# A change to a kernel

A Trainium2 kernel in raw Bass for eight cores. Each change is traced through the code before it is run; then its result is given, and at the end why.

## The inputs

The reference program's inputs, by name, type and shape, before any split over the cores:

~~~text
x: float32 [4, 256, 256]
ctx_1024: float32 [4, 256, 128]
fside_BxSx2_0: float32 [4, 256, 2]
L0_xattn_Wq: float32 [128, 128]
L0_xattn_bq: float32 [128]
L0_xattn_Wk: float32 [128, 128]
L0_xattn_bk: float32 [128]
L0_ffn_gate_weight: float32 [8, 256]
L0_ffn_gate_up_weights: float32 [8, 352, 256]
L0_ffn_down_weights: float32 [8, 256, 176]
L0_ffn_shared_gate_up: float32 [704, 256]
L0_ffn_shared_down: float32 [256, 352]
L1_xattn_Wq: float32 [256, 256]
L1_xattn_Wkv: float32 [128, 512]
L1_xattn_Wout: float32 [256, 256]
L1_xattn_bout: float32 [256]
L1_ffn_gate_w: float32 [256, 8]
L1_ffn_w1: float32 [8, 256, 128]
L1_ffn_b1: float32 [8, 128]
L1_ffn_w2: float32 [8, 128, 256]
L1_ffn_b2: float32 [8, 256]
L1_ffn_shared_w1: float32 [256, 256]
L1_ffn_shared_b1: float32 [256]
L1_ffn_shared_w2: float32 [256, 256]
L1_ffn_shared_b2: float32 [256]
~~~

## The kernel

This version passes the check below. Parts that the changes do not touch are left out, as marked.

~~~python
from contextlib import ExitStack
import concourse.bass as bass
from concourse import mybir
CORES = 8
P = 128
B, S, D = 4, 256, 256
C = 128
KT = S // P
DC = D // P
E = 8
R = E + 1
F0, FS0 = 176, 352
F1, FS1 = 128, 256
N0, N1 = E * F0 + FS0, E * F1 + FS1
NC0, NC1 = -(-N0 // P), N1 // P
SLAB = 3 * P
SLABS = [(lo, min(SLAB, N0 - lo)) for lo in range(0, N0, SLAB)]
H, HD = 32, 8
HALF = HD // 2
SLOT = 32
MAXROW = 3 * HD
HG = P // SLOT
G = H // HG
YE_PLACES = 4
SCALE = float(HD) ** -0.5
EPS = 1e-5
TWO_PI_HI, TWO_PI_LO = 6.28125, 0.0019353071795864769
ROUND = 12582912.0
PI_BELOW = 3.1415925
GUESS = float(0x5f3759df + (1 << 30) - (1 << 22))
LOWEST, LOWER = -3.0e38, -3.3e38
F32, F16, I32 = mybir.dt.float32, mybir.dt.float16, mybir.dt.int32
ALU = mybir.AluOpType
ACT = mybir.ActivationFunctionType
X = mybir.AxisListType.X
def columns(*parts):
    at, to = {}, 0
    for name, width in parts:
        at[name] = slice(to, to + width)
        to += width
    return at, to
CTX, CTX_W = columns(("ctxT", S), ("wqT", C), ("wkT", C), ("bq", 1), ("bk", 1))
TOK, TOK_W = columns(("x", D), ("ident", P), ("pos", 3 * HD), ("freq", 3 * HD), ("phase", 3 * HD),
                     ("gate0", DC * E), ("gate1", DC * E))
ATT, ATT_W = columns(("wkv", 2 * D), ("wq", DC * D), ("wout", DC * D), ("b1T", NC1))
def hid0(c):
    return min(P, N0 - c * P)
def segments(lo, n):
    edges = [(e, e * F0, (e + 1) * F0) for e in range(E)] + [(E, E * F0, N0)]
    return [(e, max(a, lo) - lo, min(z, lo + n) - lo) for e, a, z in edges if a < lo + n and z > lo]
def xattn_moe_kernel(nc, ctx_in, tok_in, att_in, hid0_in, down0_in, w1_in, w2_in, b2_in, bout_in, out):
    with ExitStack() as ctx:
        def sb(name, *shape, dt=F32):
            return ctx.enter_context(nc.sbuf_tensor(name, list(shape), dt))
        def sem(name):
            return ctx.enter_context(nc.semaphore(name))
        bank = ctx.enter_context(nc.psum_tensor("bank", [P, 8, 512], F32))
# ... lines 58 to 72 left out
        ident16, spare, spare_v = sb("ident16", P, P, dt=F16), sb("spare", P, 4), sb("spare_v", P, 1)
        xa, xb, xb_bout, xc = (sb(n, P, D) for n in ("xa", "xb", "xb_bout", "xc"))
        norms = "abqc"
        stats, mv, nhalf, newton, rstd, xn, xnT = ({s: sb(f"{n}_{s}", P, w) for s in norms} for n, w in
                                    (("stats", 6), ("mv", 2), ("nhalf", 1), ("newton", 1), ("rstd", 1), ("xn", D), ("xnT", D)))
        xnT_h, xnT_l = ({s: sb(f"{n}_{s}", P, D, dt=F16) for s in "bc"} for n in ("xnT_h", "xnT_l"))
        start, factor = sb("start", P, 1), {s: sb(f"factor_{s}", P, 1) for s in "bc"}
        half_factor, factor2 = sb("half_factor", P, 1), sb("factor2", P, 1)
        guess = {s: sb(f"guess_{s}", P, 1, dt=I32) for s in norms}
        lg, top8, top2, rest, picked, gate_f, comb = ([sb(f"{n}{i}", P, w) for i in range(2)] for n, w in
                                                  (("lg", E), ("top8", 8), ("top2", 8), ("rest", E), ("picked", E),
# ... lines 84 to 87 left out
        qT0, kT0 = sb("qT0", P, S), sb("kT0", P, S)
        nmax0, sum0, rec0 = sb("nmax0", P, KT), sb("sum0", P, KT), sb("rec0", P, KT)
        att, attT = sb("att", P, KT, S), sb("attT", P, KT, S)
        half, both, act0 = (sb(n, P, 2, SLAB) for n in ("half", "both", "act0"))
        act0T = sb("act0T", P, NC0, P)
        ang, turns, trig = (sb(n, P, 3 * HD) for n in ("ang", "turns", "trig"))
        k_s = sb("k_s", P, KT, D)
        turn_cos, turn_sin, turned = (sb(n, P, KT, D) for n in ("turn_cos", "turn_sin", "turned"))
        qa, ka = sb("qa", P, H, SLOT, dt=F16), sb("ka", P, KT, H, SLOT, dt=F16)
        va = sb("va", P, KT, H, SLOT)
        kaT = sb("kaT", P, G, S, dt=F16)
        kz = sb("kz", P, HG, G, S, dt=F16)
        qT1, qmT = sb("qT1", P, G, P, dt=F16), sb("qmT", P, G, P, dt=F16)
        WRING = 4
        weights_of, results_of = WRING * 2 * KT * P, G * P
        late_h, late_l = hid0_h[:].bitcast(F32), hid0_l[:].bitcast(F32)
        wT = late_h[:, 0:weights_of].rearrange("p (i j t q) -> p i j t q", i=WRING, j=2, t=KT)
        oT = late_h[:, weights_of:weights_of + results_of].rearrange("p (g q) -> p g q", q=P)
        orec = sb("orec", P, H)
        attn, attnT, y = (late_l[:, 2 * NC1 * P + i * D:2 * NC1 * P + (i + 1) * D] for i in range(3))
        q_s = late_l[:, 2 * NC1 * P + 3 * D:2 * NC1 * P + 3 * D + D // 2]
        attnT = attnT.rearrange("p (k q) -> p k q", k=DC)
        hid1 = late_h[:, 0:NC1 * P].rearrange("p (c t) -> p c t", t=P)
        y_odd = late_h[:, NC1 * P:NC1 * P + D]
        diag, row = (late_h[:, weights_of + results_of + i * P:weights_of + results_of + (i + 1) * P] for i in range(2))
        act1T, act1T_h, act1T_l = (a.rearrange("p (c t) -> p c t", t=P) for a in (
            late_l[:, 0:NC1 * P], hid0_l[:, 2 * NC1 * P:3 * NC1 * P], hid0_l[:, 3 * NC1 * P:4 * NC1 * P]))
        ctx_loaded, tok_loaded, att_loaded = sem("ctx_loaded"), sem("tok_loaded"), sem("att_loaded")
        slab_loaded = [sem(f"slab_loaded{i}") for i in range(len(SLABS))]
        down0_loaded, w1_loaded, w2_loaded, b2_loaded, bout_loaded = (
            sem(n) for n in ("down0_loaded", "w1_loaded", "w2_loaded", "b2_loaded", "bout_loaded"))
        out_stored = sem("out_stored")
        slots_set, ident16_ready, stir_set = sem("slots_set"), sem("ident16_ready"), sem("stir_set")
# ... lines 121 to 141 left out
        q1_psum, rstd_q_ready, q_ready, qT1_psum, qT1_ready, nat_psum, nmax_ready = (
            sem(n) for n in ("q1_psum", "rstd_q_ready", "q_ready", "qT1_psum", "qT1_ready", "nat_psum", "nmax_ready"))
        qa_ready = [sem(f"qa_ready{k}") for k in range(3)]
        qmT_psum, qmT_ready, lgT_psum, w_ready = (sem(n) for n in ("qmT_psum", "qmT_ready", "lgT_psum", "w_ready"))
# ... lines 146 to 153 left out
        ENERGY = [bank[:, 1, 0:S], bank[:, 2, 0:S]]
        ATT_T = [bank[:, 0, 0:S], bank[:, 3, 0:S]]
        XM = bank[:, 1, 0:D]
        XNT = {s: [bank[:, k, 0:P] for k in ks] for s, ks in (("a", (4, 7)), ("b", (7, 3)), ("q", (2, 0)), ("c", (5, 7)))}
        GATE = [bank[:, 7, 0:E], bank[:, 4, 0:E]]
        K1, V1 = (bank[:, k].rearrange("p (t d) -> p t d", t=KT) for k in (5, 6))
        Y0, Y1 = bank[:, 6, 0:D], bank[:, 5, 0:D]
        ATTN_T = [bank[:, 7, 0:P], bank[:, 4, 0:P]]
        COMB_T = bank[0:R, 7, 0:P]
        KEYS = [(groups, bank[:, k].bitcast(F16)[:, 0:len(groups) * S]) for groups, k in (
            (range(0, G // 4), 7), (range(G // 4, G // 2), 5), (range(G // 2, G), 3))]
        QUERIES = [(groups, bank[:, k, 0:len(groups) * HG * HD], bank[:, kT].bitcast(F16)[:, 0:len(groups) * P]) for groups, k, kT in (
            (range(0, G // 4), 6, 7), (range(G // 4, G // 2), 4, 5), (range(G // 2, G), 1, 6))]
        Q_HEADS = [slice(HG * groups[0], HG * (groups[-1] + 1)) for groups, *_ in QUERIES]
        QM_T = bank[:, 7].bitcast(F16)[:, 0:P]
        PIECES = ((range(0, G // 2), bank[:, 6], bank[:, 2]),
# ... lines 170 to 172 left out
        def gate0_place(s):
            return bank[:, 2 * (s % 2), 0:SLABS[s][1]]
        def up0_place(s):
            return bank[:, 2 * (s % 2) + 1, 0:SLABS[s][1]]
        def act0T_place(s):
            return bank[:, 4 + s % 2, 0:SLAB].rearrange("p (c t) -> p c t", t=P)
        def natural_place(g):
            return bank[:, 2 * (g % 2):2 * (g % 2) + 2].rearrange("p k (j s) -> p (k j) s", s=S)
        def logits_place(i):
            return bank[:, 4 + i % 2].rearrange("p (j t q) -> p j t q", j=2, t=KT)
        PIECES1 = [slice(lo, min(lo + 2, NC1)) for lo in (0, *range(1, NC1, 2))]
        PIECES1[0] = slice(0, 1)
        ROW = bank[:, 3, 0:P]
        def hid1_place(n):
            piece = PIECES1[n]
            return bank[:, (0, 1, 7, 5)[n % 4], 0:(piece.stop - piece.start) * P]
        def ye_place(e):
            return bank[:, 2 + e % YE_PLACES, 0:D]
        ORDER1 = list(range(E, NC1)) + list(range(E))
        def products(to, stationary, moving, first, last):
            (ah, al), (bh, bl) = stationary, moving
            nc.tensor.matmul(to, ah, bh, start=first, stop=False)
            nc.tensor.matmul(to, ah, bl, start=False, stop=False)
            return nc.tensor.matmul(to, al, bh, start=False, stop=last)
        def rotate(engine, link, n, src, factor, angles, heads, dst, high_also, ready):
            cols, pairs = slice(heads.start * HD, heads.stop * HD), 2 * (heads.stop - heads.start)
            co, si, to = (a[:, n, cols] for a in (turn_cos, turn_sin, turned))
            for dst_of, lo in ((co, 0), (si, HALF)):
                angle = angles[:, lo:lo + HALF].unsqueeze(1).to_broadcast([P, pairs, HALF])
                dst_of, src_of = (a.rearrange("p (h a) -> p h a", a=HALF) for a in (dst_of, src))
                if factor is None:
                    last = engine.tensor_tensor(dst_of, src_of, angle, ALU.mult)
                else:
                    last = engine.scalar_tensor_tensor(dst_of, src_of, factor, angle, ALU.mult, ALU.mult)
            link(last)
            cp, sp, tp = (a.rearrange("p (h i a) -> p h i a", i=2, a=HALF) for a in (co, si, to))
            whole = to.rearrange("p (h d) -> p h d", d=HD)
            parts = dst[:, heads, 0:MAXROW].rearrange("p h (k d) -> p h k d", d=HD)
            for first, second in ((parts[:, :, 0, 0:HALF], parts[:, :, 0, HALF:HD]), (tp[:, :, 0], tp[:, :, 1])):
                engine.tensor_tensor(first, cp[:, :, 0], sp[:, :, 1], ALU.subtract)
                last = engine.tensor_tensor(second, sp[:, :, 0], cp[:, :, 1], ALU.add)
            link(last)
            engine.tensor_copy(parts[:, :, high_also], whole)
            engine.tensor_tensor(parts[:, :, 3 - high_also], whole, parts[:, :, 0], ALU.subtract).then_inc(ready, 1)
        LOW_BY_DVE = ((3, 1), (4, 1))
        PIECES0 = [(s, k) for s in range(len(SLABS)) for k in range(DC)]
        def piece0(s, k):
            lo, n = SLABS[s]
            return slice(2 * (DC * lo + k * n), 2 * (DC * lo + (k + 1) * n))
        block = ctx.enter_context(nc.Block())
        @block.sync
        def _(sp):
            sp.dma_start(ctx_s[:], ctx_in).then_inc(ctx_loaded, 16)
            sp.dma_start(tok_s[:], tok_in).then_inc(tok_loaded, 16)
            sp.dma_start(att_s[:], att_in).then_inc(att_loaded, 16)
            for i, (lo, n) in enumerate(SLABS):
                part = slice(2 * DC * lo, 2 * DC * (lo + n))
                sp.dma_start(hid0_s[:, part], hid0_in[:, part]).then_inc(slab_loaded[i], 16)
            full = N0 // P
            sp.dma_start(down0_s[:, 0:full], down0_in[0:full * P].rearrange("(k p) n -> p k n", p=P)).then_inc(down0_loaded, 16)
            sp.dma_start(down0_s[0:hid0(full), full], down0_in[full * P:N0]).then_inc(down0_loaded, 16)
            sp.dma_start(bout_s[:], bout_in.partition_broadcast(P)).then_inc(bout_loaded, 16)
            sp.dma_start(w1_s[:], w1_in.rearrange("(k p) n -> p k n", p=P)).then_inc(w1_loaded, 16)
            sp.dma_start(w2_s[:], w2_in.rearrange("(k p) n -> p k n", p=P)).then_inc(w2_loaded, 16)
            sp.dma_start(b2_s[:], b2_in).then_inc(b2_loaded, 16)
            sp.wait_ge(slots_set, 2)
            for part, (groups, _) in enumerate(KEYS):
                sp.wait_ge(kaT_ready, part + 1)
                gs = slice(groups[0], groups[-1] + 1)
                for j in range(HG):
                    r = slice(SLOT * j, SLOT * (j + 1))
                    sp.dma_start(kz[r, j, gs], kaT[r, gs]).then_inc(kz_ready[part], 16)
            sp.wait_ge(y_ready, E + 1)
            sp.dma_start(out, y[:]).then_inc(out_stored, 16)
            sp.wait_ge(out_stored, 16)
        @block.gpsimd
        def _(pool):
            g = nc.gpsimd
            steps = [0]
            def link(ins):
                steps[0] += 1
                ins.then_inc(pool_step, 1)
                pool.wait_ge(pool_step, steps[0])
            g.memset(stir[:], 1.0).then_inc(stir_set, 1)
            for i in range(2):
                g.memset(top2[i][:], LOWEST)
            g.memset(spare[:], 0.0)
            g.memset(zero[:], 0.0).then_inc(zero_set, 1)
            g.memset(ones[:], 1.0).then_inc(ones_set, 1)
            g.memset(comb[1][:], 1.0)
            g.memset(qa[:, :, MAXROW:SLOT], 0.0)
            g.memset(ka[:, :, :, MAXROW + 1:SLOT], 0.0)
            g.memset(ka[:, :, :, MAXROW:MAXROW + 1], 1.0)
            g.memset(va[:, :, :, HD + 1:SLOT], 0.0)
            g.memset(va[:, :, :, HD:HD + 1], 1.0).then_inc(slots_set, 1)
            g.memset(kz[:].rearrange("p j g s -> p (j g s)").bitcast(F32), 0.0).then_inc(slots_set, 1)
            for s, k in PIECES0:
                if (s, k) not in LOW_BY_DVE:
                    part = piece0(s, k)
                    pool.wait_ge(hid0_high[s], k + 1)
                    g.tensor_tensor(hid0_l[:, part], hid0_s[:, part], hid0_h[:, part], ALU.subtract).then_inc(hid0_low[s], 1)
            pool.wait_ge(trig_ready, 1)
            pool.wait_ge(k_ready, 1)
            for t in range(KT):
                rotate(g, link, t, k_s[:, t], None, trig[:, (1 + t) * HD:(2 + t) * HD], slice(0, H), ka[:, t], 2, ka_ready)
            splits = [(w1_loaded, w1_low, *(w[:, k] for w in (w1_s, w1_h, w1_l))) for k in range(DC)]
            splits += [(w2_loaded, w2_low, *(w[:, c:c + NC1 // 2].rearrange("p c n -> p (c n)") for w in (w2_s, w2_h, w2_l)))
                       for c in (0, NC1 // 2)]
            def high_part(n):
                loaded, _, src, high, _ = splits[n]
                pool.wait_ge(loaded, 16)
                g.tensor_tensor(high, src, zero[:].to_broadcast(list(src.shape)), ALU.add).then_inc(w_high, 1)
            def low_part(n):
                _, low, src, high, rest_of = splits[n]
                pool.wait_ge(w_high, n + 1)
                g.tensor_tensor(rest_of, src, high, ALU.subtract).then_inc(low, 1)
            pool.wait_ge(zero_set, 1)
            high_part(0)
            pool.wait_ge(q_ready, 1)
            rotate(g, link, 0, q_s, None, trig[:, 0:HD], Q_HEADS[2], qa, 1, qa_ready[2])
            pool.wait_ge(bout_loaded, 16)
            pool.wait_ge(xb_ready, 1)
            g.tensor_tensor(xb_bout[:], xb[:], bout_s[:], ALU.add).then_inc(base_ready, 1)
            low_part(0)
            for n in range(1, len(splits)):
                high_part(n)
                low_part(n)
            for n, piece in enumerate(PIECES1):
                pool.wait_ge(act1T_high, n + 1)
                g.tensor_tensor(act1T_l[:, piece], act1T[:, piece], act1T_h[:, piece], ALU.subtract).then_inc(act1T_low, 1)
        @block.tensor
        def _(pe):
            mm, tr = nc.tensor.matmul, nc.tensor.transpose
            def stirred(k, times):
                for _ in range(times):
                    mm(bank[:, k, 0:512], stir[:, 0:P], stir[:], start=True, stop=True)
            def turn(s):
                pe.wait_ge(xn_ready[s], 1)
                for c in range(DC):
                    tr(XNT[s][c], xn[s][:, c * P:(c + 1) * P], ident).then_inc(xnT_psum[s], 1)
            def gate(s, layer):
                pe.wait_ge(xnT_ready[s], DC)
                for c in range(DC):
                    last = mm(GATE[layer], xnT[s][:, c * P:(c + 1) * P], gate_w[layer][:, c], start=(c == 0), stop=(c == DC - 1))
                last.then_inc(gate_psum[layer], 1)
            pe.wait_ge(stir_set, 1)
            stirred(1, 6)
            pe.wait_ge(ctx_loaded, 16)
            mm(Q0, wqT, ctxT, start=True, stop=True).then_inc(qk0_psum, 1)
            mm(K0, wkT, ctxT, start=True, stop=True).then_inc(qk0_psum, 1)
            stirred(1, 6)
            pe.wait_ge(q0_ready, 1)
            pe.wait_ge(k0_ready, 1)
            for t in range(KT):
                mm(ENERGY[t], qT0[:, t * P:(t + 1) * P], kT0[:], start=True, stop=True).then_inc(energy_psum, 1)
            turn("a")
            for t in range(KT):
# ... lines 330 to 343 left out
            def context_values(t):
                mm(V1[:, t], ctxT[:, t * P:(t + 1) * P], wkv[:, D:2 * D], start=True, stop=True).then_inc(v_psum, 1)
            def hidden0(s):
                if s >= 2:
# ... lines 348 to 363 left out
            def turn0(s):
                lo, n = SLABS[s]
                pe.wait_ge(act0_ready, s + 1)
                if s == 1:
                    pe.wait_ge(k_ready, 1)
                if s >= 2:
                    pe.wait_ge(act0T_ready, s - 1)
                for c in range(-(-n // P)):
                    m = min(P, n - c * P)
                    last = tr(act0T_place(s)[0:m, c], act0[:, s % 2, c * P:c * P + m], ident)
                last.then_inc(act0T_psum, 1)
            def down0(s):
                lo, n = SLABS[s]
                if s == 0:
                    pe.wait_ge(v_ready, 1)
                    pe.wait_ge(down0_loaded, 32)
                pe.wait_ge(act0T_ready, s + 1)
                for c in range(lo // P, -(-(lo + n) // P)):
                    m = hid0(c)
                    last = mm(Y0, act0T[0:m, c], down0_s[0:m, c], start=(c == 0), stop=(c == NC0 - 1))
                if s == len(SLABS) - 1:
                    last.then_inc(y0_psum, 1)
            def keys_turn(part):
                groups, place = KEYS[part]
                if part == 0:
                    pe.wait_ge(ka_ready, KT)
                    pe.wait_ge(ident16_ready, 1)
                    pe.wait_ge(comb_ready[0], 1)
                for n, g in enumerate(groups):
                    for t in range(KT):
                        last = tr(place[:, n * S + t * P:n * S + (t + 1) * P],
                                  ka[:, t, HG * g:HG * (g + 1)].rearrange("p h s -> p (h s)"), ident16[:])
                last.then_inc(kaT_psum, 1)
# ... lines 397 to 419 left out
            pe.wait_ge(xnT_ready["q"], DC)
            for (_, place, _), heads in zip(QUERIES, Q_HEADS):
                for c in range(DC):
                    last = mm(place, xnT["q"][:, c * P:(c + 1) * P], wq[:, c, HD * heads.start:HD * heads.stop], start=(c == 0), stop=(c == DC - 1))
                last.then_inc(q1_psum, 1)
            def queries_turn(k):
                groups, _, place = QUERIES[k]
                pe.wait_ge(qa_ready[k], 1)
                if k < 2:
                    pe.wait_ge(kaT_ready, k + 1)
                for n, g in enumerate(groups):
                    last = tr(place[:, n * P:(n + 1) * P], qa[:, HG * g:HG * (g + 1)].rearrange("p h s -> p (h s)"), ident16[:])
                last.then_inc(qT1_psum, 1)
            def natural(g):
                for k, (groups, *_) in enumerate(QUERIES):
                    if g == groups[0]:
                        pe.wait_ge(qT1_ready, k + 1)
                if g == 0:
                    pe.wait_ge(q_ready, 1)
                if g == 1:
                    pe.wait_ge(kaT_ready, 3)
                for part, (groups, _) in enumerate(KEYS):
                    if g == groups[0]:
                        pe.wait_ge(kz_ready[part], 16 * HG)
                if g >= 2:
                    pe.wait_ge(nmax_ready, g - 1)
                for k in range(HG // 2):
                    last = mm(natural_place(g)[:, 2 * k:2 * k + 2], qT1[:, g], kz[:, 2 * k:2 * k + 2, g], start=True, stop=True)
                last.then_inc(nat_psum, 1)
            def max_turn(g):
                pe.wait_ge(nmax_ready, g + 1)
                if g == 0:
                    pe.wait_ge(qT1_ready, 1)
                if g >= 1:
                    pe.wait_ge(qmT_ready, g)
                tr(QM_T, qa[:, HG * g:HG * (g + 1)].rearrange("p h s -> p (h s)"), ident16[:]).then_inc(qmT_psum, 1)
            def logits(i):
                g, k = i // 2, i % 2
                pe.wait_ge(qmT_ready, g + 1)
                if i == 1:
                    pe.wait_ge(qT1_ready, 2)
                if i >= 2:
                    pe.wait_ge(w_ready, i - 1)
                for j in range(2):
                    for t in range(KT):
                        last = mm(logits_place(i)[:, j, t], kz[:, 2 * k + j, g, t * P:(t + 1) * P], qmT[:, g], start=True, stop=True)
                last.then_inc(lgT_psum, 1)
            def values(g):
                piece = [n for n, (groups, *_) in enumerate(PIECES) if g in groups][0]
                groups, place, _ = PIECES[piece]
                if g == groups[0] and piece >= 1:
                    pe.wait_ge(nmax_ready, G - 1)
                if g == 0:
                    pe.wait_ge(qT1_ready, 3)
                pe.wait_ge(w_ready, 2 * g + 2)
                at = (g - groups[0]) * P
                for t in range(KT):
                    for j in range(HG):
                        r = slice(SLOT * j, SLOT * (j + 1))
                        last = mm(place[r, at:at + P], va[:, t, HG * g + j], wT[:, (2 * g + j // 2) % WRING, j % 2, t],
                                  start=(t == 0), stop=(t == KT - 1))
                last.then_inc(o_psum, 1)
            def back(piece, some):
                groups, _, place = PIECES[piece]
                pe.wait_ge(oT_ready[piece], 1)
                if piece == 0:
                    pe.wait_ge(nmax_ready, G)
                for g in some:
                    n = g - groups[0]
                    last = tr(place[:, n * P:(n + 1) * P], oT[:, g], ident)
                if some[-1] == groups[-1]:
                    last.then_inc(oback_psum, 1)
            def attn_turn(k):
                pe.wait_ge(attn_ready, (1, len(PIECES))[k])
                tr(ATTN_T[k], attn[:, k * P:(k + 1) * P], ident).then_inc(attnT_psum, 1)
            def project(k):
                pe.wait_ge(attnT_ready, k + 1)
                last = mm(Y1, attnT[:, k], wout[:, k], start=(k == 0), stop=(k == DC - 1))
                if k == DC - 1:
                    last.then_inc(y1_psum, 1)
            stirred(2, 5)
            queries_turn(0)
            stirred(2, 1)
            natural(0)
            natural(1)
            queries_turn(1)
            max_turn(0)
            queries_turn(2)
            natural(2)
            for g in range(G):
                logits(2 * g)
                if g + 1 < G:
                    max_turn(g + 1)
                logits(2 * g + 1)
                if g >= 1:
                    values(g - 1)
                if g + 3 < G:
                    natural(g + 3)
                if g == G - 2:
                    back(0, PIECES[0][0][:2])
            back(0, PIECES[0][0][2:])
            values(G - 1)
            back(1, PIECES[1][0])
            attn_turn(0)
            back(2, PIECES[2][0])
            project(0)
            attn_turn(1)
            project(1)
            def hidden1(n):
                if n == 0:
                    pe.wait_ge(w1_low, DC)
# ... lines 531 to 536 left out
                for i, c in enumerate(ORDER1[PIECES1[n]]):
                    for k in range(DC):
                        cols, rows = slice(c * P, (c + 1) * P), slice(k * P, (k + 1) * P)
                        last = products(hid1_place(n)[:, i * P:(i + 1) * P], (w1_h[:, k, cols], w1_l[:, k, cols]),
                                        (xnT_h["c"][:, rows], xnT_l["c"][:, rows]), k == 0, k == DC - 1)
                last.then_inc(hid1_psum, 1)
            def factor_row():
                pe.wait_ge(ones_set, 1)
                pe.wait_ge(diag_ready, 1)
                mm(ROW, ones[:], diag[:], start=True, stop=True).then_inc(row_psum, 1)
            def down1(i):
                c = ORDER1[i]
# ... lines 549 to 574 left out
            for i in range(NC1 - E, NC1):
                down1(i)
                if ORDER1[i] == 1:
                    pe.wait_ge(comb_ready[1], 1)
                    tr(COMB_T, comb[1][:], ident).then_inc(combT_psum, 1)
                if ORDER1[i] == E // 2:
                    pe.wait_ge(b2_loaded, 16)
                    pe.wait_ge(combT_ready, 1)
                    mm(SHARED1, combT[:], b2_s[:], start=False, stop=True).then_inc(shared1_psum, 1)
        @block.scalar
        def _(sc):
            act, copy = nc.scalar.activation, nc.scalar.copy
            def turn_parts(s):
                for c in range(DC):
                    sc.wait_ge(xnT_psum[s], c + 1)
                    copy(xnT_h[s][:, c * P:(c + 1) * P], XNT[s][c]).then_inc(xnT_high[s], 1)
                for c in range(DC):
                    sc.wait_ge(xnT_low[s], c + 1)
                    copy(xnT[s][:, c * P:(c + 1) * P], XNT[s][c]).then_inc(xnT_ready[s], 1)
            def split0(s, k):
                if k == 0:
                    sc.wait_ge(slab_loaded[s], 16)
                copy(hid0_h[:, piece0(s, k)], hid0_s[:, piece0(s, k)]).then_inc(hid0_high[s], 1)
            def turn(s, chunks):
                for c in chunks:
                    sc.wait_ge(xnT_psum[s], c + 1)
                    copy(xnT[s][:, c * P:(c + 1) * P], XNT[s][c]).then_inc(xnT_ready[s], 1)
            sc.wait_ge(slots_set, 1)
            act(spare[:, 1:2], spare[:, 0:1], ACT.Sin)
            sc.wait_ge(tok_loaded, 16)
            copy(ident16[:], ident).then_inc(ident16_ready, 1)
            sc.wait_ge(qk0_psum, 2)
            act(kT0[:], K0, ACT.Identity, bias=bk).then_inc(k0_ready, 1)
            sc.wait_ge(ang_ready, 1)
            act(trig[:], ang[:], ACT.Sin).then_inc(trig_ready, 1)
            act(spare[:, 2:3], spare[:, 0:1], ACT.Exp)
            for t in range(KT):
                sc.wait_ge(nmax0_ready, t + 1)
                act(att[:, t], ENERGY[t], ACT.Exp, bias=nmax0[:, t:t + 1], accum_out=sum0[:, t:t + 1]).then_inc(att_exp, 1)
            turn("a", range(DC))
            split0(0, 0)
            sc.wait_ge(attT_psum, 1)
            copy(attT[:, 0], ATT_T[0]).then_inc(attT_ready[0], 1)
            split0(0, 1)
            split0(1, 0)
            split0(1, 1)
            split0(2, 0)
            sc.wait_ge(k_psum, 1)
            copy(k_s[:].rearrange("p t d -> p (t d)"), K1.rearrange("p t d -> p (t d)")).then_inc(k_ready, 1)
            turn_parts("b")
            def take_context_values():
                sc.wait_ge(slots_set, 1)
                sc.wait_ge(v_psum, KT)
                for t in range(KT):
                    last = copy(va[:, t, :, 0:HD], V1[:, t].rearrange("p (h d) -> p h d", h=H))
                last.then_inc(v_ready, 1)
            def half0(s):
                sc.wait_ge(hid0_psum, 2 * s + 1)
                if s == 0:
                    sc.wait_ge(half_factor_ready, 1)
                if s >= 2:
                    sc.wait_ge(act0_ready, s - 1)
                act(half[:, s % 2, 0:SLABS[s][1]], gate0_place(s), ACT.Tanh, scale=half_factor[:, 0:1]).then_inc(half_ready, 1)
            def take0(s):
                lo, n = SLABS[s]
                sc.wait_ge(act0T_psum, s + 1)
                c, whole = lo // P, n // P
                last = nc.scalar.mul(act0T[:, c:c + whole], act0T_place(s)[:, 0:whole], 0.5)
                if n % P:
                    last = nc.scalar.mul(act0T[0:n % P, c + whole], act0T_place(s)[0:n % P, whole], 0.5)
                last.then_inc(act0T_ready, 1)
            def take_keys(part):
                groups, place = KEYS[part]
                sc.wait_ge(kaT_psum, part + 1)
                copy(kaT[:, groups[0]:groups[-1] + 1].rearrange("p g s -> p (g s)"), place).then_inc(kaT_ready, 1)
            split0(2, 1)
            half0(0)
            sc.wait_ge(ntop_ready[0], 1)
            act(gate_f[0][:], lg[0][:], ACT.Exp, bias=ntop[0][:], accum_out=gsum[0][:]).then_inc(gate_done[0], 1)
            split0(3, 0)
            half0(1)
# ... lines 656 to 661 left out
            take0(1)
            half0(3)
            take0(2)
            half0(4)
            take0(3)
            take0(4)
            take_keys(0)
            take_keys(1)
            turn("q", range(DC))
            take_keys(2)
            sc.wait_ge(rstd_q_ready, 1)
            sc.wait_ge(q1_psum, len(QUERIES))
            act(q_s, QUERIES[2][1], ACT.Identity, scale=rstd["q"][:, 0:1]).then_inc(q_ready, 1)
            def take_queries(k):
                groups, _, place = QUERIES[k]
                sc.wait_ge(qT1_psum, k + 1)
                copy(qT1[:, groups[0]:groups[-1] + 1].rearrange("p g q -> p (g q)"), place).then_inc(qT1_ready, 1)
            def take_max_turn(g):
                sc.wait_ge(qmT_psum, g + 1)
                copy(qmT[:, g], QM_T).then_inc(qmT_ready, 1)
            def weights(i):
                sc.wait_ge(lgT_psum, i + 1)
                if i >= WRING:
                    sc.wait_ge(o_psum, (i - WRING) // 2 + 1)
                act(wT[:, i % WRING].rearrange("p j t q -> p (j t q)"), logits_place(i).rearrange("p j t q -> p (j t q)"),
                    ACT.Exp, scale=SCALE).then_inc(w_ready, 1)
            take_queries(0)
            take_queries(1)
            take_max_turn(0)
            take_queries(2)
            for g in range(G):
                weights(2 * g)
                if g + 1 < G:
                    take_max_turn(g + 1)
                weights(2 * g + 1)
            groups, place, _ = PIECES[-1]
            sc.wait_ge(o_psum, G)
            copy(oT[:, groups[0]:groups[-1] + 1].rearrange("p g q -> p (g q)"), place).then_inc(oT_ready[-1], 1)
            for k in range(DC):
                sc.wait_ge(attnT_psum, k + 1)
                copy(attnT[:, k], ATTN_T[k]).then_inc(attnT_ready, 1)
            act(spare[:, 3:4], spare[:, 0:1], ACT.Gelu)
            turn_parts("c")
            def router():
                sc.wait_ge(ntop_ready[1], 1)
                act(gate_f[1][:], lg[1][:], ACT.Tanh, bias=ntop[1][:]).then_inc(gate_done[1], 1)
            for n, piece in enumerate(PIECES1):
                if n == len(PIECES1) // 2:
                    router()
                if n == len(PIECES1) - 1:
                    sc.wait_ge(combT_psum, 1)
                    copy(combT[:], COMB_T).then_inc(combT_ready, 1)
                sc.wait_ge(hid1_ready, n + 1)
                for i in range(piece.start, piece.stop):
                    c = ORDER1[i]
                    last = act(act1T[:, i], hid1[:, i], ACT.Gelu, bias=b1T[:, c:c + 1])
                last.then_inc(act1T_ready, 1)
                sc.wait_ge(act1T_ready, n + 1)
                copy(act1T_h[:, piece], act1T[:, piece]).then_inc(act1T_high, 1)
        @block.vector
        def _(dve):
            v = nc.vector
            steps = [0]
            def link(ins):
                steps[0] += 1
                ins.then_inc(dve_step, 1)
                dve.wait_ge(dve_step, steps[0])
            def settle():
                v.memset(spare_v[:], 0.0)
            def moments(s, src):
                link(v.bn_stats(stats[s][:], src))
                settle()
                link(v.bn_aggr(mv[s][:], stats[s][:]))
            def half_variance(s):
                link(v.tensor_scalar(nhalf[s][:], mv[s][:, 1:2], EPS, -0.5, ALU.add, ALU.mult))
            def lessened(s, by):
                link(v.tensor_scalar(nhalf[s][:], nhalf[s][:], by[:, 0:1], by[:, 0:1], ALU.mult, ALU.mult))
            def guess_root(s, to):
                link(v.tensor_scalar(guess[s][:], nhalf[s][:].bitcast(I32), 1, None, ALU.logical_shift_right))
                link(v.tensor_scalar(to[:].bitcast(I32), guess[s][:], -1.0, GUESS, ALU.mult, ALU.add))
            def newton_step(s, to):
                link(v.tensor_scalar(newton[s][:], to[:], to[:, 0:1], nhalf[s][:, 0:1], ALU.mult, ALU.mult))
                link(v.scalar_tensor_tensor(to[:], newton[s][:], 1.5, to[:], ALU.add, ALU.mult))
            def centred(s, src):
                v.tensor_scalar(xn[s][:], src, mv[s][:, 0:1], None, ALU.subtract).then_inc(xn_ready[s], 1)
            def scaled(s, src, by):
                v.tensor_scalar(xn[s][:], src, mv[s][:, 0:1], by[:, 0:1], ALU.subtract, ALU.mult).then_inc(xn_ready[s], 1)
            def turn_low(s):
                for c in range(DC):
                    dve.wait_ge(xnT_high[s], c + 1)
                    cols = slice(c * P, (c + 1) * P)
                    v.tensor_tensor(xnT_l[s][:, cols], XNT[s][c], xnT_h[s][:, cols], ALU.subtract).then_inc(xnT_low[s], 1)
            def split0(s, k):
                part = piece0(s, k)
                dve.wait_ge(hid0_high[s], k + 1)
                v.tensor_tensor(hid0_l[:, part], hid0_s[:, part], hid0_h[:, part], ALU.subtract).then_inc(hid0_low[s], 1)
            def gated(s):
                n = SLABS[s][1]
                dve.wait_ge(half_ready, s + 1)
                link(v.scalar_tensor_tensor(both[:, s % 2, 0:n], half[:, s % 2, 0:n], 1.0, gate0_place(s), ALU.add, ALU.mult))
            def top_two(i, meanwhile):
# ... lines 763 to 767 left out
                if i == 0:
                    v.tensor_scalar(ntop[0][:], top8[0][:, 0:1], -1.0, None, ALU.mult).then_inc(ntop_ready[0], 1)
                else:
                    link(v.tensor_tensor(gsum[1][:], top8[1][:, 0:1], top8[1][:, 1:2], ALU.add))
                    v.tensor_scalar(ntop[1][:], gsum[1][:], -0.5, None, ALU.mult).then_inc(ntop_ready[1], 1)
                meanwhile()
                link(v.tensor_copy(top2[i][:, 0:2], top8[i][:, 0:2]))
# ... lines 775 to 783 left out
            for part in (TWO_PI_HI, TWO_PI_LO):
                link(v.scalar_tensor_tensor(ang[:], turns[:], -part, ang[:], ALU.mult, ALU.add))
            v.tensor_scalar(ang[:], ang[:], PI_BELOW, -PI_BELOW, ALU.min, ALU.max).then_inc(ang_ready, 1)
            dve.wait_ge(qk0_psum, 1)
            v.tensor_scalar(qT0[:], Q0, bq, None, ALU.add).then_inc(q0_ready, 1)
            moments("a", x)
            centred("a", x)
            for t in range(KT):
                dve.wait_ge(energy_psum, t + 1)
                v.tensor_reduce(nmax0[:, t:t + 1], ENERGY[t], X, ALU.max, negate=True).then_inc(nmax0_ready, 1)
            for t in range(KT):
                dve.wait_ge(att_exp, t + 1)
                link(v.reciprocal(rec0[:, t:t + 1], sum0[:, t:t + 1]))
                v.tensor_scalar(att[:, t], att[:, t], rec0[:, t:t + 1], None, ALU.mult).then_inc(att_ready, 1)
            dve.wait_ge(attT_psum, 1)
            v.tensor_copy(attT[:, 1], ATT_T[1]).then_inc(attT_ready[1], 1)
# ... lines 800 to 812 left out
            for _ in range(2):
                newton_step("b", factor["b"])
            v.tensor_scalar(half_factor[:], factor["b"][:], 0.5, None, ALU.mult).then_inc(half_factor_ready, 1)
            link(v.tensor_tensor(factor2[:], factor["b"][:], factor["b"][:], ALU.mult))
            top_two(0, meanwhile=lambda: gated(0))
# ... lines 818 to 822 left out
            for s, (lo, n) in enumerate(SLABS):
# ... lines 824 to 828 left out
                for e, a, z in segments(lo, n):
                    weight = comb[0][:, e:e + 1] if e < E else factor2[:, 0:1]
                    last = v.scalar_tensor_tensor(act0[:, s % 2, a:z], both[:, s % 2, a:z], weight, up0_place(s)[:, a:z], ALU.mult, ALU.mult)
                last.then_inc(act0_ready, 1)
# ... lines 833 to 835 left out
                    split0(4, 1)
            dve.wait_ge(y0_psum, 1)
            v.tensor_tensor(xb[:], xa[:], Y0, ALU.add).then_inc(xb_ready, 1)
            dve.wait_ge(xb_ready, 1)
            moments("q", xb[:])
            centred("q", xb[:])
            half_variance("q")
            guess_root("q", rstd["q"])
            for _ in range(3):
                newton_step("q", rstd["q"])
            dve.wait_ge(trig_ready, 1)
            v.memset(spare_v[:], 0.0).then_inc(rstd_q_ready, 1)
            for k in range(2):
                dve.wait_ge(q1_psum, k + 1)
                rotate(v, link, 0, QUERIES[k][1], rstd["q"][:, 0:1], trig[:, 0:HD], Q_HEADS[k], qa, 1, qa_ready[k])
            def take_values(piece):
                groups, place, _ = PIECES[piece]
                dve.wait_ge(o_psum, groups[-1] + 1)
                v.tensor_copy(oT[:, groups[0]:groups[-1] + 1].rearrange("p g q -> p (g q)"), place).then_inc(oT_ready[piece], 1)
            def divide(piece):
                groups, _, place = PIECES[piece]
                hs = slice(HG * groups[0], HG * (groups[-1] + 1))
                slots = place.rearrange("p (h s) -> p h s", s=SLOT)
                dve.wait_ge(oback_psum, piece + 1)
                link(v.reciprocal(orec[:, hs], slots[:, :, HD]))
                v.tensor_tensor(attn[:].rearrange("p (h d) -> p h d", d=HD)[:, hs], slots[:, :, 0:HD],
                                orec[:, hs].unsqueeze(2).to_broadcast([P, HG * len(groups), HD]), ALU.mult).then_inc(attn_ready, 1)
            for g in range(G):
                dve.wait_ge(nat_psum, g + 1)
                v.tensor_reduce(qa[:, HG * g:HG * (g + 1), MAXROW], natural_place(g), X, ALU.max, negate=True).then_inc(nmax_ready, 1)
            for piece in range(len(PIECES) - 1):
                take_values(piece)
            for piece in range(len(PIECES)):
                divide(piece)
            dve.wait_ge(base_ready, 1)
            dve.wait_ge(y1_psum, 1)
            link(v.tensor_tensor(xc[:], xb_bout[:], Y1, ALU.add))
            moments("c", xc[:])
            half_variance("c")
            guess_root("c", start)
            scaled("c", xc[:], start)
            lessened("c", start)
            link(v.tensor_scalar(factor["c"][:], nhalf["c"][:], 1.5, None, ALU.add))
            newton_step("c", factor["c"])
            turn_low("c")
            newton_step("c", factor["c"])
            v.tensor_scalar(diag[:], ident, factor["c"][:, 0:1], None, ALU.mult).then_inc(diag_ready, 1)
            dve.wait_ge(row_psum, 1)
            v.tensor_copy(row[:], ROW).then_inc(row_ready, 1)
            dve.wait_ge(row_ready, 1)
            def normed(n):
                piece = PIECES1[n]
                dve.wait_ge(hid1_psum, n + 1)
                v.tensor_tensor(hid1[:, piece], hid1_place(n).rearrange("p (c t) -> p c t", t=P),
                                row[:].unsqueeze(1).to_broadcast([P, piece.stop - piece.start, P]), ALU.mult).then_inc(hid1_ready, 1)
# ... lines 891 to 897 left out
            def add(e):
                total = y_odd if e % 2 else y
                dve.wait_ge(ye_psum, e + 1)
                if e == 0:
                    dve.wait_ge(comb_ready[1], 1)
                if e >= 2:
                    dve.wait_ge(y_ready, e - 1)
                if e == 1:
                    v.tensor_scalar(y_odd[:], ye_place(e), comb[1][:, e:e + 1], None, ALU.mult).then_inc(y_ready, 1)
                else:
                    v.scalar_tensor_tensor(total[:], ye_place(e), comb[1][:, e:e + 1], (xc if e == 0 else total)[:],
                                           ALU.mult, ALU.add).then_inc(y_ready, 1)
# ... lines 910 to 922 left out
def kernel(**inputs):
# ... lines 924 to 927 left out
    def stacked(experts, shared):
        return np.concatenate([experts.reshape(E * F0, D), shared])
    def by_partition(a):
        return a.reshape(-1, P, a.shape[-1]).transpose(1, 0, 2)
    def pairs_apart(w):
        return w.reshape(-1, H, HALF, 2).transpose(0, 1, 3, 2).reshape(-1, D)
# ... lines 934 to 950 left out
    freq = np.tile(np.tile((10000.0 ** (-np.arange(2) / 2)).astype(np.float32), 4), 3)
    phase = np.tile(np.repeat(np.array([np.pi / 2, 0], np.float32), HALF), 3)
    heads_in = np.concatenate([i["L0_xattn_Wq"].T, i["L0_xattn_Wk"].T, i["L0_xattn_bq"][:, None], i["L0_xattn_bk"][:, None]], 1)
    gates = [by_partition(g).reshape(P, -1) for g in (i["L0_ffn_gate_weight"].T, i["L1_ffn_gate_w"])]
    def own(core):
        b, rows = core * P // S, slice(core * P % S, core * P % S + P)
        pos = i["fside_BxSx2_0"][b]
        tiles = np.stack([pos[rows], *pos.reshape(KT, P, 2)], 1)
        angles = np.tile(np.repeat(tiles, 2, axis=2), (1, 1, 2)).reshape(P, 3 * HD)
        return {
            "ctx": np.concatenate([i["ctx_1024"][b].T, heads_in], 1),
            "tok": np.concatenate([i["x"][b, rows], np.eye(P, dtype=np.float32), angles,
                                   np.broadcast_to(freq, (P, 3 * HD)), np.broadcast_to(phase, (P, 3 * HD)), *gates], 1),
            **shared,
        }
# ... lines 966 to 968 left out
    args = [nc.dram_tensor(f"in_{n}", given[0][f"in_{n}"].shape, F32, kind="ExternalInput").ap() for n in order]
    args.append(nc.dram_tensor("out_dram", (P, D), F32, kind="ExternalOutput").ap())
# ... lines 971 to 974 left out
~~~

## The check

Each version is built for the chip and then run in the instruction-level simulator with its race detector on. The run must end, and the outputs must be finite and agree with the reference within bounds. A version can fail by a data race, a semaphore race, a deadlock, NaN or inf, wrong values, a read of memory that it has not written, or a refusal by the build. The simulator fills memory that was never written with NaN and refuses most reads of bytes that still belong to an earlier tile.

## Change 1, to the kernel above

~~~diff
--- before.py
+++ after.py
@@ -97,7 +97,7 @@
         va = sb("va", P, KT, H, SLOT)
         kaT = sb("kaT", P, G, S, dt=F16)
         kz = sb("kz", P, HG, G, S, dt=F16)
-        qT1, qmT = sb("qT1", P, G, P, dt=F16), sb("qmT", P, G, P, dt=F16)
+        qT1, qmT, qmT_half = sb("qT1", P, G, P, dt=F16), sb("qmT", P, G, P, dt=F16), sb("qmT_half", P, P, dt=F16)
         WRING = 4
         weights_of, results_of = WRING * 2 * KT * P, G * P
         late_h, late_l = hid0_h[:].bitcast(F32), hid0_l[:].bitcast(F32)
@@ -105,7 +105,7 @@
         oT = late_h[:, weights_of:weights_of + results_of].rearrange("p (g q) -> p g q", q=P)
         orec = sb("orec", P, H)
         attn, attnT, y = (late_l[:, 2 * NC1 * P + i * D:2 * NC1 * P + (i + 1) * D] for i in range(3))
-        q_s = late_l[:, 2 * NC1 * P + 3 * D:2 * NC1 * P + 3 * D + D // 2]
+        q_s = late_l[:, 2 * NC1 * P + 3 * D:2 * NC1 * P + 3 * D + 3 * D // 4]
         attnT = attnT.rearrange("p (k q) -> p k q", k=DC)
         hid1 = late_h[:, 0:NC1 * P].rearrange("p (c t) -> p c t", t=P)
         y_odd = late_h[:, NC1 * P:NC1 * P + D]
@@ -219,6 +219,9 @@
         def piece0(s, k):
             lo, n = SLABS[s]
             return slice(2 * (DC * lo + k * n), 2 * (DC * lo + (k + 1) * n))
+        def later_queries(k):
+            heads, first = Q_HEADS[k], Q_HEADS[1].start
+            return q_s[:, HD * (heads.start - first):HD * (heads.stop - first)]
         block = ctx.enter_context(nc.Block())
         @block.sync
         def _(sp):
@@ -288,8 +291,9 @@
                 g.tensor_tensor(rest_of, src, high, ALU.subtract).then_inc(low, 1)
             pool.wait_ge(zero_set, 1)
             high_part(0)
-            pool.wait_ge(q_ready, 1)
-            rotate(g, link, 0, q_s, None, trig[:, 0:HD], Q_HEADS[2], qa, 1, qa_ready[2])
+            for k in (1, 2):
+                pool.wait_ge(q_ready, k)
+                rotate(g, link, 0, later_queries(k), None, trig[:, 0:HD], Q_HEADS[k], qa, 1, qa_ready[k])
             pool.wait_ge(bout_loaded, 16)
             pool.wait_ge(xb_ready, 1)
             g.tensor_tensor(xb_bout[:], xb[:], bout_s[:], ALU.add).then_inc(base_ready, 1)
@@ -435,40 +439,42 @@
                     if g == groups[0]:
                         pe.wait_ge(qT1_ready, k + 1)
                 if g == 0:
-                    pe.wait_ge(q_ready, 1)
+                    pe.wait_ge(q_ready, 2)
                 if g == 1:
                     pe.wait_ge(kaT_ready, 3)
                 for part, (groups, _) in enumerate(KEYS):
                     if g == groups[0]:
                         pe.wait_ge(kz_ready[part], 16 * HG)
                 if g >= 2:
-                    pe.wait_ge(nmax_ready, g - 1)
+                    pe.wait_ge(nmax_ready, g)
                 for k in range(HG // 2):
                     last = mm(natural_place(g)[:, 2 * k:2 * k + 2], qT1[:, g], kz[:, 2 * k:2 * k + 2, g], start=True, stop=True)
                 last.then_inc(nat_psum, 1)
-            def max_turn(g):
-                pe.wait_ge(nmax_ready, g + 1)
-                if g == 0:
+            def max_turn(m):
+                g = max(m - 1, 0)
+                pe.wait_ge(nmax_ready, m + 1)
+                if m == 0:
                     pe.wait_ge(qT1_ready, 1)
-                if g >= 1:
-                    pe.wait_ge(qmT_ready, g)
+                if m >= 1:
+                    pe.wait_ge(qmT_ready, m)
                 tr(QM_T, qa[:, HG * g:HG * (g + 1)].rearrange("p h s -> p (h s)"), ident16[:]).then_inc(qmT_psum, 1)
             def logits(i):
                 g, k = i // 2, i % 2
-                pe.wait_ge(qmT_ready, g + 1)
+                pe.wait_ge(qmT_ready, g + 2 if i else 1)
+                rows = qmT[:, g] if i else qmT_half[:]
                 if i == 1:
                     pe.wait_ge(qT1_ready, 2)
                 if i >= 2:
                     pe.wait_ge(w_ready, i - 1)
                 for j in range(2):
                     for t in range(KT):
-                        last = mm(logits_place(i)[:, j, t], kz[:, 2 * k + j, g, t * P:(t + 1) * P], qmT[:, g], start=True, stop=True)
+                        last = mm(logits_place(i)[:, j, t], kz[:, 2 * k + j, g, t * P:(t + 1) * P], rows, start=True, stop=True)
                 last.then_inc(lgT_psum, 1)
             def values(g):
                 piece = [n for n, (groups, *_) in enumerate(PIECES) if g in groups][0]
                 groups, place, _ = PIECES[piece]
                 if g == groups[0] and piece >= 1:
-                    pe.wait_ge(nmax_ready, G - 1)
+                    pe.wait_ge(nmax_ready, G)
                 if g == 0:
                     pe.wait_ge(qT1_ready, 3)
                 pe.wait_ge(w_ready, 2 * g + 2)
@@ -483,7 +489,7 @@
                 groups, _, place = PIECES[piece]
                 pe.wait_ge(oT_ready[piece], 1)
                 if piece == 0:
-                    pe.wait_ge(nmax_ready, G)
+                    pe.wait_ge(nmax_ready, G + 1)
                 for g in some:
                     n = g - groups[0]
                     last = tr(place[:, n * P:(n + 1) * P], oT[:, g], ident)
@@ -504,17 +510,20 @@
             natural(1)
             queries_turn(1)
             max_turn(0)
-            queries_turn(2)
-            natural(2)
             for g in range(G):
                 logits(2 * g)
+                if g == 0:
+                    max_turn(1)
+                    natural(2)
                 if g + 1 < G:
-                    max_turn(g + 1)
+                    max_turn(g + 2)
                 logits(2 * g + 1)
                 if g >= 1:
                     values(g - 1)
                 if g + 3 < G:
                     natural(g + 3)
+                if g == 0:
+                    queries_turn(2)
                 if g == G - 2:
                     back(0, PIECES[0][0][:2])
             back(0, PIECES[0][0][2:])
@@ -671,14 +680,15 @@
             take_keys(2)
             sc.wait_ge(rstd_q_ready, 1)
             sc.wait_ge(q1_psum, len(QUERIES))
-            act(q_s, QUERIES[2][1], ACT.Identity, scale=rstd["q"][:, 0:1]).then_inc(q_ready, 1)
+            for k in (1, 2):
+                act(later_queries(k), QUERIES[k][1], ACT.Identity, scale=rstd["q"][:, 0:1]).then_inc(q_ready, 1)
             def take_queries(k):
                 groups, _, place = QUERIES[k]
                 sc.wait_ge(qT1_psum, k + 1)
                 copy(qT1[:, groups[0]:groups[-1] + 1].rearrange("p g q -> p (g q)"), place).then_inc(qT1_ready, 1)
-            def take_max_turn(g):
-                sc.wait_ge(qmT_psum, g + 1)
-                copy(qmT[:, g], QM_T).then_inc(qmT_ready, 1)
+            def take_max_turn(m):
+                sc.wait_ge(qmT_psum, m + 1)
+                copy(qmT[:, m - 1] if m else qmT_half[:], QM_T).then_inc(qmT_ready, 1)
             def weights(i):
                 sc.wait_ge(lgT_psum, i + 1)
                 if i >= WRING:
@@ -688,11 +698,14 @@
             take_queries(0)
             take_queries(1)
             take_max_turn(0)
-            take_queries(2)
             for g in range(G):
+                if g == 0:
+                    take_max_turn(1)
                 weights(2 * g)
+                if g == 1:
+                    take_queries(2)
                 if g + 1 < G:
-                    take_max_turn(g + 1)
+                    take_max_turn(g + 2)
                 weights(2 * g + 1)
             groups, place, _ = PIECES[-1]
             sc.wait_ge(o_psum, G)
@@ -845,9 +858,8 @@
                 newton_step("q", rstd["q"])
             dve.wait_ge(trig_ready, 1)
             v.memset(spare_v[:], 0.0).then_inc(rstd_q_ready, 1)
-            for k in range(2):
-                dve.wait_ge(q1_psum, k + 1)
-                rotate(v, link, 0, QUERIES[k][1], rstd["q"][:, 0:1], trig[:, 0:HD], Q_HEADS[k], qa, 1, qa_ready[k])
+            dve.wait_ge(q1_psum, 1)
+            rotate(v, link, 0, QUERIES[0][1], rstd["q"][:, 0:1], trig[:, 0:HD], Q_HEADS[0], qa, 1, qa_ready[0])
             def take_values(piece):
                 groups, place, _ = PIECES[piece]
                 dve.wait_ge(o_psum, groups[-1] + 1)
@@ -862,6 +874,10 @@
                                 orec[:, hs].unsqueeze(2).to_broadcast([P, HG * len(groups), HD]), ALU.mult).then_inc(attn_ready, 1)
             for g in range(G):
                 dve.wait_ge(nat_psum, g + 1)
+                if g == 0:
+                    for k in range(2):
+                        v.tensor_reduce(qa[:, 2 * k:2 * k + 2, MAXROW], natural_place(0)[:, 2 * k:2 * k + 2], X, ALU.max, negate=True).then_inc(nmax_ready, 1)
+                    continue
                 v.tensor_reduce(qa[:, HG * g:HG * (g + 1), MAXROW], natural_place(g), X, ALU.max, negate=True).then_inc(nmax_ready, 1)
             for piece in range(len(PIECES) - 1):
                 take_values(piece)
~~~

### Trace

1. Hunks in order.
 - `qmT_half`: new SBUF tensor, P by P fp16, 256 bytes a partition.
 - `q_s` grows from 128 to 192 fp32 columns of `late_l`.
 - `later_queries(k)`: columns of `q_s` for k = 1, 2.
 - Pool: rotates query parts 1 and 2, on `q_ready` 1 and 2.
 - PE: `natural` waits shift (`q_ready` 2, `nmax_ready` g); `max_turn(m)` runs nine times; `logits(0)` uses `qmT_half`; `values` and `back` thresholds rise by one; `queries_turn(2)` and `natural(2)` move.
 - ACT: two scaled copies into `q_s`, `take_max_turn(m)`, and moved `take_queries(2)`.
 - DVE: only query part 0 is rotated; the g = 0 maximum becomes two reductions, each incrementing `nmax_ready`.

2. Is `q_s` inside its tensor? NC1 = 10, so it starts at 2560 + 768 = 3328 and ends at 3520. The last `piece0` ends at 2 * 2 * 1760 = 7040 fp16, which is 3520 fp32. It fits exactly, and it starts after `y`, which ends at 3328. `Q_HEADS` are 0:8, 8:16, 16:32, so `later_queries(1)` is columns 0:64 and `later_queries(2)` is 64:192. The old low halves there were read by the hidden matmuls of layer 0. Their printed successors put `y0_psum` ahead of the "q" normalisation, and ACT writes `q_s` only after `sc.wait_ge(q1_psum, len(QUERIES))`. The tail of `hidden0` is partly left out, but nothing new arises there. The allocation total cannot be formed; growth is 256 bytes.

3. Query PSUM. Parts 0, 1, 2 lie in banks 6, 4, 1. DVE reads bank 6 after `q1_psum` 1; ACT reads 4 and 1 after `q1_psum` 3. Does PE overwrite bank 4 or 1 early? `natural(0)` writes banks 0 and 1 after `pe.wait_ge(q_ready, 2)`, and `logits(0)` writes bank 4 later on PE. The second ACT increment follows the first on a strict FIFO queue, so both are closed. Pool reads only SBUF, which is legal since it cannot touch PSUM.

4. Pool rotation. `rotate` with n = 0 for k = 1 uses columns 64:128 of `turn_cos`, `turn_sin`, `turned`; k = 2 uses 128:256; DVE's k = 0 uses 0:64. The three are disjoint. Inside each, `link` waits separate producers from consumers, `trig_ready` was awaited earlier on Pool, and `qa_ready[1]` is now incremented once by Pool. The tail of each `qa` slot (`MAXROW:SLOT`) was zeroed by Pool.

5. Semaphore counts. `nmax_ready` now totals 2 + 7 = 9. `natural(2)` awaits 2: both reductions of group 0 have read banks 0 and 1. `natural(3)` awaits 3 and `natural(7)` awaits 7, which covers group 5, the earlier user of banks 2 and 3. `values(4)`, if it opens a piece, awaits 8, covering groups 0 to 6. `back(0)` awaits 9. `max_turn(m)` awaits m + 1: m = 1 needs 2, m = 8 needs 9. All are reachable, and one engine makes all the increments in order.

6. Does the moved order lock up? PE: `max_turn(0)`, `logits(0)`, `max_turn(1)`, `natural(2)`, `max_turn(2)`, `logits(1)`, `natural(3)`, `queries_turn(2)`. ACT: `take_max_turn(0)`, `take_max_turn(1)`, `weights(0)`, `take_max_turn(2)`, `weights(1)`, `weights(2)`, `take_queries(2)`. `max_turn(1)` needs `qmT_ready` 1, from the first take; `natural(2)` needs `qT1_ready` 2, from `take_queries(1)`. In trip g = 1, `logits(2)` needs `w_ready` 1, and `weights(2)` then frees `take_queries(2)`, ahead of `values(0)` and `natural(4)`, which need `qT1_ready` 3. At g = 6, `max_turn(8)` needs `nmax_ready` 9, from `natural(7)`, issued at g = 4. No cycle.

7. Bank reuse. `queries_turn(2)` writes bank 6, which DVE left before `qa_ready[0]`, awaited in `queries_turn(0)`. `values(0)` writes bank 6 after `pe.wait_ge(qT1_ready, 3)`. `QM_T` in bank 7 is guarded by `pe.wait_ge(qmT_ready, m)`. `logits(1)` in bank 5 has `qT1_ready` 2.

8. The split maximum. On DVE, for g = 0: k = 0 writes `qa[:, 0:2, 24]` and brings `nmax_ready` to 1; k = 1 then writes `qa[:, 2:4, 24]` and brings it to 2. DVE has no wait between them. On PE, `max_turn(0)` has m = 0, g = 0: `pe.wait_ge(nmax_ready, m + 1)` is a wait for 1, and then `tr(QM_T, qa[:, HG * g:HG * (g + 1)]...)` reads `qa[:, 0:4]`, all 32 slots of each head. That read includes `qa[:, 2:4, 24]`.

9. Does something else order that read against the second write? PE issues before it `natural(0)`, `natural(1)` and `queries_turn(1)`. Their waits are `qT1_ready`, `q_ready`, `kaT_ready`, `kz_ready` and `qa_ready[1]`, from ACT, SP's DMAs and Pool; `qa_ready[1]` no longer comes from DVE. None follows the second reduction. In the other direction, the second reduction waits only on `nat_psum` 1, which comes from `natural(0)`, before the transpose. So neither order is enforced: the overview page of the Trainium skill says the engines run in parallel and meet only through semaphores.

10. Would the stale bytes change values? `logits(0)` has k = 0, so it uses `kz[:, 0]` and `kz[:, 1]`. Their rows for slots 2 and 3 are zero, since `kz` was cleared and SP fills only `kz[r, j, gs]`. The unmaxed column is finite either way (0 from the memset, or the maximum), so its product is 0. `max_turn(1)`, after `nmax_ready` 2, fills `qmT[:, 0]` fully for `logits(1)`. The result is therefore numerically insensitive, but the two accesses still overlap: PE reads, DVE writes, 2 heads by one fp16 on 128 partitions.

11. Weighing. The allocation, banks, counts and ordering of the remaining places close. One fault stands: the transpose in `max_turn(0)` reads four heads' slots after an increment covering only two, while DVE's second reduction writes the other two, with no edge between them on any schedule. The values would survive it; a race detector that compares accesses should not. The forecast is a data race on `qa[:, 2:4, MAXROW]`.

Verdict before the run: it fails with a data race (chance of passing: 6 in 100).

### Result

The version failed with a data race.

~~~text
RaceCondition: Single-core race (core 0)
READ(qa) without proper synchronization with prior op WRITE(qa) which is DVE instruction #104, but this READ is only synchronized with DVE instructions through #103.
Prior Instruction I-1215 : DVE TensorReduce out=[dt.float16@qa_set+88:[[1024, 128], [32, 2]]] in=[dt.float32@bank_set+512:[[4096, 128], [256, 2], [1, 256]]] op=AluOpType.max axis=AxisListType.X negate=True  update:S[nmax_ready]++1
Current Instruction I-433 :  PE Matmult wait:S[qT1_ready]>=1 out=[dt.float16@bank_set+7168:[[8192, 128], [1, 128]]] in=[dt.float16@ident16_set:[[128, 128], [1, 128]], dt.float16@qa_set:[[1024, 128], [1, 128]]] start_tensor_calc=True stop_tensor_calc=True is_transpose=True tile_size=(128, 128) tile_position=(0, 0)  update:S[qmT_psum]++1
~~~

## Trying a fix

Step 8 found this fault. I-433 is `max_turn(0)`'s transpose, synchronized through DVE #103, the first reduction. I-1215 is #104, the second, writing `qa` elements 88 and 120. The read must cover only heads 0 and 1; a wait for 2 would undo the split.

~~~diff
--- before.py
+++ after.py
@@ -458,9 +458,11 @@
                 if m >= 1:
                     pe.wait_ge(qmT_ready, m)
-                tr(QM_T, qa[:, HG * g:HG * (g + 1)].rearrange("p h s -> p (h s)"), ident16[:]).then_inc(qmT_psum, 1)
+                heads = HG if m else HG // 2
+                tr(QM_T[0:SLOT * heads], qa[:, HG * g:HG * g + heads].rearrange("p h s -> p (h s)"), ident16[:]).then_inc(qmT_psum, 1)
             def logits(i):
                 g, k = i // 2, i % 2
                 pe.wait_ge(qmT_ready, g + 2 if i else 1)
-                rows = qmT[:, g] if i else qmT_half[:]
+                depth = P if i else P // 2
+                rows = qmT[:, g] if i else qmT_half[0:depth]
                 if i == 1:
                     pe.wait_ge(qT1_ready, 2)
@@ -469,5 +471,5 @@
                 for j in range(2):
                     for t in range(KT):
-                        last = mm(logits_place(i)[:, j, t], kz[:, 2 * k + j, g, t * P:(t + 1) * P], rows, start=True, stop=True)
+                        last = mm(logits_place(i)[:, j, t], kz[0:depth, 2 * k + j, g, t * P:(t + 1) * P], rows, start=True, stop=True)
                 last.then_inc(lgT_psum, 1)
             def values(g):
@@ -689,5 +691,8 @@
             def take_max_turn(m):
                 sc.wait_ge(qmT_psum, m + 1)
-                copy(qmT[:, m - 1] if m else qmT_half[:], QM_T).then_inc(qmT_ready, 1)
+                if m:
+                    copy(qmT[:, m - 1], QM_T).then_inc(qmT_ready, 1)
+                else:
+                    copy(qmT_half[0:P // 2], QM_T[0:P // 2]).then_inc(qmT_ready, 1)
             def weights(i):
                 sc.wait_ge(lgT_psum, i + 1)
~~~

The first transpose reads `qa` elements 0 to 63, clear of the writes at 88 and 120, and `nmax_ready` 1 covers elements 24 and 56. Copy and matmul use the same 64 partitions, where heads 0 and 1 have all their nonzero `kz` rows, so the logits keep their values. Counts and allocation are unchanged. The new risk is the 64-row matmul and 64-partition transpose; both start at partition 0. A hidden fault elsewhere is the larger doubt. Chance of passing: 88 in 100.

The patched version passed the check.

The run confirms that the race on `qa` is gone; it ran in the simulator, not on a chip, and no run tested a hunk alone. The patch cures the fault, adds no order and keeps the early start; the upper 64 partitions of `qmT_half` now go unused. "The read must cover only heads 0 and 1" is too strong: in `max_turn(0)` a wait for 2 also closes the race, leaving two reductions but losing that start.

## Why change 1 failed

A semaphore wait orders a reader only after the work that its count covers, and the engines are ordered only by semaphores, as the overview page of the Trainium skill states. Before the change one reduction covered all four heads of group 0, so a wait for 1 sufficed.

On a chip (not run) the code points to no wrong values: the raced column is 0 from Pool's memset or a maximum, and only `logits(0)` reads that copy, against rows 64 to 127 of `kz[:, 0]` and `kz[:, 1]`, which stay zero.

The trace in hindsight. The forecast was right. Steps 8 and 9 decided it and hold. Step 2's exact fit rests on the declaration of `hid0_l`, which is left out, and its claim that the old low halves were already read rests on `hidden0`, which is partly left out; step 5 hedged `values(4)` because `PIECES` is cut. The patched version leaves the bank, count and order changes of steps 3 to 7 in place, and the passing run raised nothing there, in the simulator only. Step 10's claim that values survive has no run of its own, since the detector stopped first, but the zero rows of `kz` support it.

To carry over. When one reduction is split into several that each increment the same semaphore, recount every wait on it and compare the extent each waiter reads with what that count covers. A consumer started on the first half must read only that half unless something else orders the rest; that the rest is multiplied by zero does not order it.
